# A change to a kernel

A Trainium2 kernel in Tile for eight cores. Each change is traced through the code before it is run; then its result is given, and at the end why.

## The inputs

From the reference program:

~~~python
kernel_name = 'mk_conv_seq_d2_conv_nchw256_8379a1'
_drawn_inputs = setup_float32
def setup_float32(seed: int = 0):
    np.random.seed(seed)
    _w = jnp.asarray
    def _rec_inputs():
        import jax
        import jax.numpy as jnp
        _gk = jax.random.key(0)
        x = -0.0002928 + 1 * jax.random.normal(jax.random.fold_in(_gk, 1), (4, 256, 64, 64), jnp.float32)
        return x
    x = _rec_inputs()
    def _L0_conv_setup():
        import jax, jax.numpy as jnp
        import numpy as np
        from jax import lax
        B, C, H, W = (4, 256, 64, 64)
        DN = ('NCHW', 'OIHW', 'NCHW')
        key = jax.random.key(0)
        k1, k2, k3, k4, k5 = jax.random.split(key, 5)
        x = jax.random.normal(k1, (B, C, H, W), dtype=jnp.float32)
        w1 = jax.random.normal(k2, (128, C, 7, 7), dtype=jnp.float32) * 0.02
        b1 = jax.random.normal(k3, (128,), dtype=jnp.float32) * 0.02
        w2 = jax.random.normal(k4, (49, 128, 1, 1), dtype=jnp.float32) * 0.02
        b2 = jax.random.normal(k5, (49,), dtype=jnp.float32) * 0.02
        return {'x': x, 'w1': w1, 'b1': b1, 'w2': w2, 'b2': b2}
    _L0_conv_all = _L0_conv_setup()
    _L0_conv_in = {k: v for k, v in _L0_conv_all.items() if k in ('w1', 'b1', 'w2', 'b2', )}
    del _L0_conv_all
    def _L1_conv_setup():
        import jax, jax.numpy as jnp
        import numpy as np
        LN_EPS = 1e-05
        key = jax.random.key(0)
        k0, k1, k2, k3, k4 = jax.random.split(key, 5)
        B_, F_, H_, T_ = (8, 256, 64, 512)
        S = 32
        x = jax.random.normal(k0, (B_, F_, H_, T_), dtype=jnp.float32)
        A = 0.1 * jax.random.normal(k1, (S, S), dtype=jnp.float32)
        Bvec = 0.1 * jax.random.normal(k2, (S,), dtype=jnp.float32)
        Cmat = 0.1 * jax.random.normal(k3, (S, F_), dtype=jnp.float32)
        D = 0.1 * jax.random.normal(k4, (F_,), dtype=jnp.float32)
        ln_w = jnp.ones((F_,), dtype=jnp.float32)
        ln_b = jnp.zeros((F_,), dtype=jnp.float32)
        return {'x': x, 'A': A, 'Bvec': Bvec, 'Cmat': Cmat, 'D': D, 'ln_w': ln_w, 'ln_b': ln_b}
    _L1_conv_all = _L1_conv_setup()
    _L1_conv_in = {k: v for k, v in _L1_conv_all.items() if k in ('A', 'Bvec', 'Cmat', 'D', 'ln_w', 'ln_b', )}
    del _L1_conv_all
    return {
        "x": x,
        "L0_conv_w1": _L0_conv_in["w1"],
        "L0_conv_b1": _L0_conv_in["b1"],
        "L0_conv_w2": _L0_conv_in["w2"],
        "L0_conv_b2": _L0_conv_in["b2"],
        "L1_conv_A": _L1_conv_in["A"],
        "L1_conv_Bvec": _L1_conv_in["Bvec"],
        "L1_conv_Cmat": _L1_conv_in["Cmat"],
        "L1_conv_D": _L1_conv_in["D"],
        "L1_conv_ln_w": _L1_conv_in["ln_w"],
        "L1_conv_ln_b": _L1_conv_in["ln_b"],
    }
def setup_float32(seed=0):
    import zlib
    import numpy as np
    out = dict(_drawn_inputs(seed))
    spreads = {'L1_conv_ln_w': (1.0, 0.2), 'L1_conv_ln_b': (0.0, 0.1)}
    factors = {'L0_conv_b1': 8.0, 'L0_conv_b2': 3.067}
    for name, (base, spread) in spreads.items():
        noise = np.random.default_rng([zlib.crc32(name.encode()), seed]).standard_normal(out[name].shape)
        drawn = base * np.exp(spread * noise) if base else spread * noise
        out[name] = jnp.asarray(drawn.astype(out[name].dtype))
    for name, factor in factors.items():
        out[name] = (out[name] * factor).astype(out[name].dtype)
    return out
def setup_inputs():
    return {k: jnp.asarray(v).astype(jnp.bfloat16) for k, v in setup_float32(0).items()}
~~~

## The kernel

This version passes the check below.

~~~python
import numpy as np
import ml_dtypes
import concourse.bass as bass
from concourse import mybir
from concourse.libnrt import PhysicalAddress
from concourse.replica_groups import logical_to_physical_core_id
from concourse.kernels.custom_comms.operand import get_peer_info
BF = mybir.dt.bfloat16
F32 = mybir.dt.float32
ACT = mybir.ActivationFunctionType
ALU = mybir.AluOpType
AX = mybir.AxisListType
ET = mybir.EngineType
NCH = 4
KB = 22
KS = 140
def input_shard_spec():
    return {"x": (("core_a", "core_b"), None, None, None)}
def _constants():
    bf = ml_dtypes.bfloat16
    p = np.arange(128)
    w = p // 4
    ident = np.eye(128, dtype=np.float32)
    rotm = np.zeros((128, 7, 128), np.float32)
    for k in range(7):
        rotm[p, k, p] = (w % 7 == k)
    cols = np.arange(35)
    band = (np.abs(cols[None, :] - w[:, None]) <= 3).astype(np.float32)
    return np.concatenate([ident, rotm.reshape(128, -1), band], axis=1).astype(bf)
def kernel(tc, ins, outs):
    nc = tc.nc
    out = outs[0]
    x, w1, b1 = ins["x"], ins["L0_conv_w1"], ins["L0_conv_b1"]
    w2, b2 = ins["L0_conv_w2"], ins["L0_conv_b2"]
    A, Bv, Cm = ins["L1_conv_A"], ins["L1_conv_Bvec"], ins["L1_conv_Cmat"]
    Dv, lw, lb = ins["L1_conv_D"], ins["L1_conv_ln_w"], ins["L1_conv_ln_b"]
    cst_d = nc.inline_tensor(_constants(), name="k_consts")
    half = nc.sync.snap(nc.sync.partition_id() % 2)
    pools = []
    def pool(name, bufs=1, psum=False):
        cm = (tc.psum_pool if psum else tc.sbuf_pool)(name=name, bufs=bufs)
        pools.append(cm)
        return cm.__enter__()
    cst = pool("cst")
    big = pool("big")
    w1p = tc.sbuf_pool(name="w1p", bufs=1)
    w1pool = w1p.__enter__()
    recv = big.tile([128, NCH, 7, 2, 512], BF, name="recv")
    with tc.collective(replica_groups=[list(range(8))], shared_outs=[recv[:]], sems=NCH) as cc:
        xn = big.tile([128, 2, 48, 64], BF, name="xn")
        nc.gpsimd.memset(xn[:, :, 0:6, :], 0.0)
        nc.gpsimd.memset(xn[:, :, 38:48, :], 0.0)
        xsrc = x[0].rearrange("(h c) r w -> c h r w", h=2)
        for h in range(2):
            nc.sync.dma_start(out=xn[:, h, bass.ds(6 - 6 * half, 38), :],
                              in_=xsrc[:, h, bass.ds(26 * half, 38), :])
        consts = cst.tile([128, 128 + 896 + 35], BF, name="consts")
        nc.scalar.dma_start(out=consts[:], in_=cst_d[:, :])
        ident = consts[:, 0:128]
        band = consts[:, 1024:1059]
        def rotm(k):
            return consts[:, 128 + 128 * k:256 + 128 * k]
        w2n = cst.tile([49, 128], BF, name="w2n")
        nc.scalar.dma_start(out=w2n[:], in_=w2.rearrange("o c a b -> o (c a b)"))
        b1t = cst.tile([128, 1], BF, name="b1t")
        nc.scalar.dma_start(out=b1t[:], in_=b1.rearrange("(c a) -> c a", a=1))
        b2t = cst.tile([1, 49], BF, name="b2t")
        nc.scalar.dma_start(out=b2t[:], in_=b2.rearrange("(a c) -> a c", a=1))
        w1t = w1pool.tile([128, 256, 49], BF, name="w1t")
        w1s = w1.rearrange("o c a b -> o c (a b)")
        for q in range(4):
            nc.sync.dma_start(out=w1t[:, 64 * q:64 * q + 64, :], in_=w1s[:, 64 * q:64 * q + 64, :])
        An = cst.tile([32, 32], BF, name="An")
        nc.scalar.dma_start(out=An[:], in_=A[:, :])
        Bb = cst.tile([32, 1], BF, name="Bb")
        nc.scalar.dma_start(out=Bb[:], in_=Bv.rearrange("(c a) -> c a", a=1))
        Cb = cst.tile([32, 256], BF, name="Cb")
        nc.scalar.dma_start(out=Cb[:], in_=Cm[:, :])
        Dbc = cst.tile([128, 256], BF, name="Dbc")
        nc.scalar.dma_start(out=Dbc[:], in_=Dv.rearrange("(a c) -> a c", a=1).broadcast_to([128, 256]))
        lnb16 = cst.tile([128, 2, 2], BF, name="lnb16")
        nc.scalar.dma_start(out=lnb16[:, 0, :], in_=lw.rearrange("(h c) -> c h", h=2))
        nc.scalar.dma_start(out=lnb16[:, 1, :], in_=lb.rearrange("(h c) -> c h", h=2))
        ln = cst.tile([128, 2, 2], F32, name="ln")
        nc.vector.tensor_copy(ln[:], lnb16[:])
        ones = cst.tile([1, 128], BF, name="ones")
        nc.vector.memset(ones[:], 1.0)
        xi = big.tile([128, 2, KB * KS + 12], BF, name="xi")
        nc.gpsimd.memset(xi[:, :, 0:12], 0.0)
        nc.gpsimd.memset(xi[:, :, 12:12 + KB * KS].rearrange("p h (k f) -> p h k f", f=KS)[:, :, :, 128:140], 0.0)
        xd = big.tile([128, 2, 2, 24, 64], BF, name="xd")
        xT = [big.tile([128, 6 if d == 0 else 5, 2, 2, 256], BF, name=f"xT{d}") for d in range(4)]
        for h in range(2):
            for s in range(2):
                nc.vector.tensor_copy(
                    xd[:, h, s], xn[:, h].rearrange("p (k s) w -> p k s w", s=2)[:, :, s, :])
        for h in range(2):
            dst = xi[:, h, 12:12 + KB * KS].rearrange("p (k f) -> p k f", f=KS)[:, :, 0:128]
            dst = dst.rearrange("p k (w s) -> p k s w", s=2)
            src = xn[:, h, 0:44].rearrange("p (k s) w -> p k s w", s=2)
            for s in range(2):
                eng = nc.vector if s == 0 else nc.gpsimd
                eng.tensor_copy(dst[:, :, s], src[:, :, s])
        W = big.tile([128, 2, 7, 7, 49], BF, name="W")
        with tc.psum_pool(name="pre", bufs=2) as pre:
            for a in range(6):
                pt = pre.tile([128, 2, 2, 256], BF, name="pt")
                for s in range(2):
                    for e in range(2):
                        for h in range(2):
                            flat = xd[:, h, s].rearrange("p k w -> p (k w)")
                            nc.tensor.transpose(pt[:, s, e, 128 * h:128 * h + 128],
                                                flat[:, 256 * a + e:256 * a + 256:2], ident)
                if a % 2:
                    nc.vector.tensor_copy(xT[0][:, a], pt[:])
                else:
                    nc.scalar.copy(xT[0][:, a], pt[:])
            for d in range(1, 4):
                nc.scalar.dma_start(out=xT[d][0:128 - 32 * d], in_=xT[0][32 * d:128, 0:5])
                nc.scalar.dma_start(out=xT[d][128 - 32 * d:128], in_=xT[0][0:32 * d, 1:6])
            w2T = cst.tile([128, 49], BF, name="w2T")
            pw = pre.tile([128, 49], BF, name="pw", tag="pt")
            nc.tensor.transpose(pw[:], w2n[:], ident[0:49, 0:49])
            nc.vector.tensor_copy(w2T[:], pw[:])
            pb = pre.tile([1, 49], F32, name="pb", tag="pt")
            nc.tensor.matmul(pb[:], b1t[:], w2T[:], start=True, stop=True)
            bs = cst.tile([1, 49], F32, name="bs")
            nc.vector.tensor_tensor(bs[:], pb[:], b2t[:], ALU.add)
            bhi = cst.tile([1, 4, 49], BF, name="bhi")
            blo = cst.tile([1, 4, 49], BF, name="blo")
            bh1 = cst.tile([1, 49], BF, name="bh1")
            nc.vector.tensor_copy(bh1[:], bs[:])
            for m in range(4):
                nc.vector.tensor_copy(bhi[:, m], bh1[:])
                nc.vector.tensor_tensor(blo[:, m], bs[:], bh1[:], ALU.subtract)
            n = 0
            for h in range(2):
                for v in range(7):
                    pf = pre.tile([128, 7, 49], F32, name="pf")
                    for u in range(7):
                        nc.tensor.matmul(pf[:, 6 - u], w1t[:, 128 * h:128 * h + 128, 7 * u + v], w2T[:],
                                         start=True, stop=True)
                    if n % 2:
                        nc.vector.tensor_copy(W[:, h, v], pf[:])
                    else:
                        nc.scalar.copy(W[:, h, v], pf[:])
                    n += 1
            P = cst.tile([32, 6, 32], F32, name="P")
            Q = cst.tile([32, 6, 32], F32, name="Q")
            S = cst.tile([32, 64], F32, name="S")
            pa = pre.tile([32, 32], BF, name="pa", tag="ps")
            nc.tensor.transpose(pa[:], An[:], ident[0:32, 0:32])
            nc.vector.tensor_copy(P[:, 0], An[:])
            nc.vector.tensor_copy(Q[:, 0], pa[:])
            nc.vector.tensor_copy(S[:, 0:1], Bb[:])
            for i in range(6):
                n = 1 << i
                pS = pre.tile([32, 96], F32, name="pS", tag="ps")
                nc.tensor.matmul(pS[:, 0:n], Q[:, i], S[:, 0:n], start=True, stop=True)
                nc.vector.tensor_scalar(S[:, n:2 * n], pS[:, 0:n], S[:, n - 1:n], None, ALU.add)
                if i < 5:
                    nc.tensor.matmul(pS[:, 32:64], Q[:, i], P[:, i], start=True, stop=True)
                    nc.tensor.matmul(pS[:, 64:96], P[:, i], Q[:, i], start=True, stop=True)
                    nc.vector.tensor_copy(P[:, i + 1], pS[:, 32:64])
                    nc.vector.tensor_copy(Q[:, i + 1], pS[:, 64:96])
            Sp = cst.tile([32, 2, 2, 32], F32, name="Sp")
            Cf = cst.tile([32, 256], F32, name="Cf")
            nc.vector.tensor_copy(Cf[:], Cb[:])
            for s in range(2):
                nc.vector.tensor_copy(Sp[:, s], S[:].rearrange("p (w e) -> p e w", e=2))
            py = pre.tile([128, 256], F32, name="py", tag="ps")
            nc.tensor.matmul(py[:], Sp[:].rearrange("p s e w -> p (s e w)"), Cf[:], start=True, stop=True)
            yc = cst.tile([128, 256], BF, name="yc")
            nc.vector.tensor_copy(yc[:], py[:])
        w1p.__exit__(None, None, None)
        wk = pool("wk", 2)
        plg = pool("plg", 3, True)
        prt = pool("prt", 1, True)
        pbt = pool("pbt", 1, True)
        po = pool("po", 2, True)
        pfin = pool("pfin", 1, True)
        obs = []
        lgs = {}
        def conv_step(k):
            lo, hi = max(0, k - 3), min(15, k + 3)
            segs = []
            m = lo
            while m <= hi:
                e = min(hi, 4 * (m // 4) + 3)
                segs.append((m // 4, m, e))
                m = e + 1
            for ch, _, _ in segs:
                if ch not in lgs:
                    lgs[ch] = plg.tile([128, 4, 49], F32, name="lg")
                    nc.tensor.matmul(lgs[ch][:], ones[:], bhi[:], start=True, stop=False, skip_group_check=True)
                    nc.tensor.matmul(lgs[ch][:], ones[:], blo[:], start=False, stop=False, skip_group_check=True)
            for h in range(2):
                for v in range(7):
                    base = (k + 3) * KS + 4 * v
                    st = xi[:, h, base:base + 128]
                    for ch, m0, m1 in segs:
                        i0 = m0 - k + 3
                        nc.tensor.matmul(lgs[ch][:, m0 - 4 * ch:m1 - 4 * ch + 1], st,
                                         W[:, h, v, i0:i0 + m1 - m0 + 1],
                                         start=False, stop=(h == 1 and v == 6 and k == m1 + 3),
                                         skip_group_check=True)
        I32 = mybir.dt.int32
        def rsqrt(dst, var, n):
            ve = wk.tile([128, n, 1], F32, name="ve")
            nc.vector.tensor_scalar(ve[:], var, 1e-5, None, ALU.add)
            hi = wk.tile([128, n, 1], I32, name="hi")
            nc.vector.tensor_scalar(hi[:], ve[:].bitcast(I32), 1, None, ALU.logical_shift_right)
            nc.vector.tensor_scalar(dst.bitcast(I32), hi[:], -1.0, float(0x5F3759DF), ALU.mult, ALU.add)
            t = wk.tile([128, n, 1], F32, name="t")
            for _ in range(3):
                nc.vector.tensor_tensor(t[:], dst, dst, ALU.mult)
                nc.vector.scalar_tensor_tensor(t[:], t[:], -0.5, ve[:], ALU.mult, ALU.mult)
                nc.vector.scalar_tensor_tensor(dst, t[:], 1.5, dst, ALU.add, ALU.mult)
        def post(ch):
            lg = lgs[ch]
            mx = wk.tile([128, 4], F32, name="mx")
            nc.vector.tensor_reduce(mx[:], lg[:], AX.X, ALU.max)
            sh = wk.tile([128, 4, 49], F32, name="sh")
            nc.vector.tensor_tensor(sh[:], lg[:], mx[:].unsqueeze(2).broadcast_to([128, 4, 49]), ALU.subtract)
            e2 = wk.tile([128, 28, 2, 7], BF, name="e2")
            shv = sh[:].rearrange("p m (u v) -> p (m u) v", v=7)
            nc.scalar.activation(e2[:], shv.unsqueeze(2).broadcast_to([128, 28, 2, 7]), ACT.Exp)
            sm = wk.tile([128, 4], F32, name="sm")
            e2m = e2[:].rearrange("p (m u) d v -> p m u d v", m=4)
            nc.vector.tensor_reduce(sm[:], e2m[:, :, :, 0, :], AX.XY, ALU.add)
            rs = wk.tile([128, 4], F32, name="rs")
            nc.vector.reciprocal(rs[:], sm[:])
            en = wk.tile([128, 28, 14], BF, name="en")
            nc.vector.tensor_tensor(en[:].rearrange("p (m u) f -> p m (u f)", m=4),
                                    e2[:].rearrange("p (m u) d v -> p m (u d v)", m=4),
                                    rs[:].unsqueeze(2).broadcast_to([128, 4, 98]), ALU.mult)
            pr = prt.tile([128, 28, 7], F32, name="pr")
            for kp in range(7):
                c = (3 - kp) % 7
                nc.tensor.matmul(pr[:], rotm(kp), en[:, :, c:c + 7], start=kp == 0, stop=kp == 6)
            BT = wk.tile([128, 28, 32], BF, name="BT")
            nc.vector.tensor_tensor(
                BT[:, :, 0:28].rearrange("p a (j r) -> p a j r", r=7),
                pr[:].unsqueeze(2).broadcast_to([128, 28, 4, 7]),
                band[:, 0:28].rearrange("p (j r) -> p j r", r=7).unsqueeze(1).broadcast_to([128, 28, 4, 7]),
                ALU.mult)
            nc.vector.tensor_tensor(
                BT[:, :, 28:32], pr[:, :, 0:4],
                band[:, 28:32].unsqueeze(1).broadcast_to([128, 28, 4]), ALU.mult)
            pB = pbt.tile([128, 2, 4, 128], BF, name="pB")
            BTm = BT[:].rearrange("p (m u) w -> p m (u w)", m=4)
            for m in range(4):
                nc.tensor.transpose(pB[:, 0, m], BTm[:, m, 0:128], ident)
            for m in range(4):
                nc.tensor.transpose(pB[0:96, 1, m], BTm[:, m, 128:224], ident)
            Bs = wk.tile([128, 2, 4, 128], BF, name="Bs")
            nc.scalar.copy(Bs[:, 0], pB[:, 0])
            nc.vector.tensor_copy(Bs[0:96, 1], pB[0:96, 1])
            pF = pfin.tile([128, 2, 4, 128], BF, name="pF")
            ob = big.tile([128, 2, 512], BF, name=f"ob{ch}")
            obs.append(ob)
            y = wk.tile([128, 4, 256], BF, name="y")
            st = wk.tile([128, 4, 6], F32, name="st")
            mv = wk.tile([128, 4, 2], F32, name="mv")
            for j in range(2):
                o = po.tile([128, 2, 256], F32, name="o")
                for mm in range(2):
                    m = 2 * j + mm
                    for K, kt in ((128, 0), (96, 1)):
                        for s in range(2):
                            for e in range(2):
                                q = 32 * (2 * s + e)
                                nc.tensor.matmul(o[q:q + 32, mm], Bs[0:K, kt, m, 2 * e + s::4],
                                                 xT[m][0:K, ch + kt, s, e], start=kt == 0, stop=kt == 1,
                                                 tile_position=(0, q))
                z = wk.tile([128, 2, 256], BF, name="z")
                nc.vector.tensor_tensor(z[:], o[:], Dbc[:].unsqueeze(1).broadcast_to([128, 2, 256]), ALU.mult)
                nc.vector.tensor_tensor(z[:], z[:], yc[:].unsqueeze(1).broadcast_to([128, 2, 256]), ALU.add)
                g = wk.tile([128, 2, 256], BF, name="g")
                nc.scalar.activation(g[:], z[:], ACT.Gelu)
                nc.vector.tensor_tensor(y[:, 2 * j:2 * j + 2], o[:], g[:], ALU.add)
                for mm in range(2):
                    nc.vector.bn_stats(st[:, 2 * j + mm], y[:, 2 * j + mm])
                    nc.vector.bn_aggr(mv[:, 2 * j + mm], st[:, 2 * j + mm])
            rstd = wk.tile([128, 4, 1], F32, name="rstd")
            rsqrt(rstd[:], mv[:, :, 1:2], 4)
            yn = wk.tile([128, 4, 256], BF, name="yn")
            for m in range(4):
                nc.vector.tensor_scalar(yn[:, m], y[:, m], mv[:, m, 0:1], rstd[:, m], ALU.subtract, ALU.mult)
                for h in range(2):
                    nc.tensor.transpose(pF[:, h, m], yn[:, m, 128 * h:128 * h + 128], ident)
            for h in range(2):
                dst = ob[:, h].rearrange("p (r w e) -> p r e w", r=8, e=2)
                srcv = pF[:, h].rearrange("p m (s e w) -> p (m s) e w", s=2, e=2)
                nc.scalar.activation(dst, srcv, ACT.Identity, bias=ln[:, 1, h:h + 1], scale=ln[:, 0, h:h + 1])
        for k in range(-3, 19):
            conv_step(k)
            if k >= 6 and (k - 6) % 4 == 0:
                post((k - 6) // 4)
        for arm in tc.SwitchCoreId(engines=[ET.Pool, ET.SP], n=128):
            rank = arm.logical % 8
            base = arm.logical - rank
            def pa(r):
                return PhysicalAddress.from_phys(logical_to_physical_core_id(base + r, arm.node_id_4), node_id=arm.node_id_4)
            if rank:
                to = get_peer_info(pa(rank), pa(0))
                for ch in range(NCH):
                    cc.remote_dma(recv[:, ch, rank - 1], obs[ch][:], remote_sem=cc.sems[ch],
                                  pid=to.peer_pid, routing_id=to.peer_routing_id, dma_engine_mask=to.peer_dma_mask)
            else:
                cc.wait_entry_barrier(synchronizes=[recv[:]])
                def store(r, ch, src):
                    b, hf = r // 2, r % 2
                    dst = out[b].rearrange("(h c) r w -> c h (r w)", h=2)
                    dst = dst[:, :, (32 * hf + 8 * ch) * 64:(32 * hf + 8 * ch + 8) * 64]
                    nc.sync.dma_start(out=dst, in_=src)
                for ch in range(NCH):
                    store(0, ch, obs[ch][:])
                    total = sum(bin(get_peer_info(pa(r), pa(0)).peer_dma_mask).count("1") for r in range(1, 8))
                    cc.wait_inc(cc.sems[ch], total, acquire=[recv[:, ch]])
                    for r in range(1, 8):
                        store(r, ch, recv[:, ch, r - 1])
    for cm in reversed(pools):
        cm.__exit__(None, None, None)
~~~

## The check

Each version is built for the chip and then run in the instruction-level simulator with its race detector on. The run must end, and the outputs must be finite and agree with the reference within bounds. A version can fail by a data race, a semaphore race, a deadlock, NaN or inf, wrong values, a read of memory that it has not written, or a refusal by the build. The simulator fills memory that was never written with NaN and refuses most reads of bytes that still belong to an earlier tile. Tile gives a tile its slot at its first write; tiles of one tag take their slots in the order in which the code first writes them, while other ready work may be reordered; a deadlock over slots is found when the kernel is built.

## Change 1, to the kernel above

~~~diff
--- before.py
+++ after.py
@@ -11,11 +11,13 @@
 ALU = mybir.AluOpType
 AX = mybir.AxisListType
 ET = mybir.EngineType
-NCH = 4
+CHUNKS = ((0, 4), (4, 4), (8, 4), (12, 4))
+NCH = len(CHUNKS)
 KB = 22
 KS = 140
 def input_shard_spec():
-    return {"x": (("core_a", "core_b"), None, None, None)}
+    return {"x": (("core_a", "core_b"), None, None, None),
+            "L0_conv_w1": (None, ("core_a", "core_b", "hbm"), None, None)}
 def _constants():
     bf = ml_dtypes.bfloat16
     p = np.arange(128)
@@ -45,31 +47,33 @@
     big = pool("big")
     w1p = tc.sbuf_pool(name="w1p", bufs=1)
     w1pool = w1p.__enter__()
-    recv = big.tile([128, NCH, 7, 2, 512], BF, name="recv")
-    with tc.collective(replica_groups=[list(range(8))], shared_outs=[recv[:]], sems=NCH) as cc:
-        xn = big.tile([128, 2, 48, 64], BF, name="xn")
-        nc.gpsimd.memset(xn[:, :, 0:6, :], 0.0)
-        nc.gpsimd.memset(xn[:, :, 38:48, :], 0.0)
-        xsrc = x[0].rearrange("(h c) r w -> c h r w", h=2)
-        for h in range(2):
-            nc.sync.dma_start(out=xn[:, h, bass.ds(6 - 6 * half, 38), :],
-                              in_=xsrc[:, h, bass.ds(26 * half, 38), :])
+    recv = [big.tile([128, 7, 2, 128 * n], BF, name=f"recv{i}") for i, (_, n) in enumerate(CHUNKS)]
+    W = big.tile([128, 2, 7, 7, 49], BF, name="W")
+    with tc.collective(replica_groups=[list(range(8))], shared_outs=[W[:]] + [t[:] for t in recv],
+                       sems=NCH + 1) as cc:
+        w2n = cst.tile([49, 128], BF, name="w2n")
+        nc.scalar.dma_start(out=w2n[:], in_=w2.rearrange("o c a b -> o (c a b)"))
+        w1t = w1pool.tile([128, 32, 49], BF, name="w1t")
+        nc.sync.dma_start(out=w1t[:], in_=w1.rearrange("o c a b -> o c (a b)"))
         consts = cst.tile([128, 128 + 896 + 35], BF, name="consts")
         nc.scalar.dma_start(out=consts[:], in_=cst_d[:, :])
         ident = consts[:, 0:128]
         band = consts[:, 1024:1059]
+        xn = big.tile([128, 2, 48, 64], BF, name="xn")
+        nc.gpsimd.memset(xn[:, :, 0:6, :], 0.0)
+        nc.gpsimd.memset(xn[:, :, 38:48, :], 0.0)
+        xsrc = x[0].rearrange("(r h j) y w -> h r j y w", h=2, j=16)
+        for h in range(2):
+            for r in range(8):
+                pass
+            nc.sync.dma_start(out=xn[:, h, bass.ds(6 - 6 * half, 38), :],
+                              in_=xsrc[h][:, :, bass.ds(26 * half, 38), :])
         def rotm(k):
             return consts[:, 128 + 128 * k:256 + 128 * k]
-        w2n = cst.tile([49, 128], BF, name="w2n")
-        nc.scalar.dma_start(out=w2n[:], in_=w2.rearrange("o c a b -> o (c a b)"))
         b1t = cst.tile([128, 1], BF, name="b1t")
         nc.scalar.dma_start(out=b1t[:], in_=b1.rearrange("(c a) -> c a", a=1))
         b2t = cst.tile([1, 49], BF, name="b2t")
         nc.scalar.dma_start(out=b2t[:], in_=b2.rearrange("(a c) -> a c", a=1))
-        w1t = w1pool.tile([128, 256, 49], BF, name="w1t")
-        w1s = w1.rearrange("o c a b -> o c (a b)")
-        for q in range(4):
-            nc.sync.dma_start(out=w1t[:, 64 * q:64 * q + 64, :], in_=w1s[:, 64 * q:64 * q + 64, :])
         An = cst.tile([32, 32], BF, name="An")
         nc.scalar.dma_start(out=An[:], in_=A[:, :])
         Bb = cst.tile([32, 1], BF, name="Bb")
@@ -81,27 +85,41 @@
         lnb16 = cst.tile([128, 2, 2], BF, name="lnb16")
         nc.scalar.dma_start(out=lnb16[:, 0, :], in_=lw.rearrange("(h c) -> c h", h=2))
         nc.scalar.dma_start(out=lnb16[:, 1, :], in_=lb.rearrange("(h c) -> c h", h=2))
+        ones = cst.tile([1, 128], BF, name="ones")
+        nc.vector.memset(ones[:], 1.0)
+        w2T = cst.tile([128, 49], BF, name="w2T")
+        F = w1pool.tile([32, 7, 7, 49], BF, name="F")
+        with tc.psum_pool(name="pfold", bufs=1) as pfp:
+            pw = pfp.tile([128, 49], BF, name="pw")
+            nc.tensor.transpose(pw[:], w2n[:], ident[0:49, 0:49])
+            nc.vector.tensor_copy(w2T[:], pw[:])
+            for v in range(7):
+                pf = pfp.tile([32, 7, 49], F32, name="pf", bufs=7)
+                for u in range(7):
+                    nc.tensor.matmul(pf[:, 6 - u], w1t[:, :, 7 * u + v], w2T[:], start=True, stop=True)
+                if v % 2:
+                    nc.vector.tensor_copy(F[:, v], pf[:])
+                else:
+                    nc.scalar.copy(F[:, v], pf[:])
+        got = cc.remote_dma_broadcast_einops(
+            W[:].rearrange("p h v u o -> p h (v u o)"), F[:].rearrange("p v u o -> p (v u o)"),
+            remote_sem=cc.sems[NCH], rearrange=None, repeat="R (h j) f -> S (R j) h f", sizes={"h": 2})
         ln = cst.tile([128, 2, 2], F32, name="ln")
         nc.vector.tensor_copy(ln[:], lnb16[:])
-        ones = cst.tile([1, 128], BF, name="ones")
-        nc.vector.memset(ones[:], 1.0)
         xi = big.tile([128, 2, KB * KS + 12], BF, name="xi")
         nc.gpsimd.memset(xi[:, :, 0:12], 0.0)
         nc.gpsimd.memset(xi[:, :, 12:12 + KB * KS].rearrange("p h (k f) -> p h k f", f=KS)[:, :, :, 128:140], 0.0)
         xd = big.tile([128, 2, 2, 24, 64], BF, name="xd")
         xT = [big.tile([128, 6 if d == 0 else 5, 2, 2, 256], BF, name=f"xT{d}") for d in range(4)]
         for h in range(2):
-            for s in range(2):
-                nc.vector.tensor_copy(
-                    xd[:, h, s], xn[:, h].rearrange("p (k s) w -> p k s w", s=2)[:, :, s, :])
-        for h in range(2):
             dst = xi[:, h, 12:12 + KB * KS].rearrange("p (k f) -> p k f", f=KS)[:, :, 0:128]
             dst = dst.rearrange("p k (w s) -> p k s w", s=2)
             src = xn[:, h, 0:44].rearrange("p (k s) w -> p k s w", s=2)
+            nc.vector.tensor_copy(dst[:, :, 0], src[:, :, 0])
+            nc.scalar.copy(dst[:, :, 1], src[:, :, 1])
             for s in range(2):
-                eng = nc.vector if s == 0 else nc.gpsimd
-                eng.tensor_copy(dst[:, :, s], src[:, :, s])
-        W = big.tile([128, 2, 7, 7, 49], BF, name="W")
+                nc.gpsimd.tensor_copy(
+                    xd[:, h, s], xn[:, h].rearrange("p (k s) w -> p k s w", s=2)[:, :, s, :])
         with tc.psum_pool(name="pre", bufs=2) as pre:
             for a in range(6):
                 pt = pre.tile([128, 2, 2, 256], BF, name="pt")
@@ -111,17 +129,16 @@
                             flat = xd[:, h, s].rearrange("p k w -> p (k w)")
                             nc.tensor.transpose(pt[:, s, e, 128 * h:128 * h + 128],
                                                 flat[:, 256 * a + e:256 * a + 256:2], ident)
-                if a % 2:
-                    nc.vector.tensor_copy(xT[0][:, a], pt[:])
-                else:
-                    nc.scalar.copy(xT[0][:, a], pt[:])
+                for h in range(2):
+                    dst = xT[0][:, a].rearrange("p s e (r h j) -> p (s e) r h j", h=2, j=16)[:, :, :, h]
+                    src = pt[:].rearrange("p s e (h r j) -> p (s e) h r j", h=2, j=16)[:, :, h]
+                    if h:
+                        nc.vector.tensor_copy(dst, src)
+                    else:
+                        nc.scalar.copy(dst, src)
             for d in range(1, 4):
                 nc.scalar.dma_start(out=xT[d][0:128 - 32 * d], in_=xT[0][32 * d:128, 0:5])
                 nc.scalar.dma_start(out=xT[d][128 - 32 * d:128], in_=xT[0][0:32 * d, 1:6])
-            w2T = cst.tile([128, 49], BF, name="w2T")
-            pw = pre.tile([128, 49], BF, name="pw", tag="pt")
-            nc.tensor.transpose(pw[:], w2n[:], ident[0:49, 0:49])
-            nc.vector.tensor_copy(w2T[:], pw[:])
             pb = pre.tile([1, 49], F32, name="pb", tag="pt")
             nc.tensor.matmul(pb[:], b1t[:], w2T[:], start=True, stop=True)
             bs = cst.tile([1, 49], F32, name="bs")
@@ -133,18 +150,6 @@
             for m in range(4):
                 nc.vector.tensor_copy(bhi[:, m], bh1[:])
                 nc.vector.tensor_tensor(blo[:, m], bs[:], bh1[:], ALU.subtract)
-            n = 0
-            for h in range(2):
-                for v in range(7):
-                    pf = pre.tile([128, 7, 49], F32, name="pf")
-                    for u in range(7):
-                        nc.tensor.matmul(pf[:, 6 - u], w1t[:, 128 * h:128 * h + 128, 7 * u + v], w2T[:],
-                                         start=True, stop=True)
-                    if n % 2:
-                        nc.vector.tensor_copy(W[:, h, v], pf[:])
-                    else:
-                        nc.scalar.copy(W[:, h, v], pf[:])
-                    n += 1
             P = cst.tile([32, 6, 32], F32, name="P")
             Q = cst.tile([32, 6, 32], F32, name="Q")
             S = cst.tile([32, 64], F32, name="S")
@@ -172,153 +177,163 @@
             nc.tensor.matmul(py[:], Sp[:].rearrange("p s e w -> p (s e w)"), Cf[:], start=True, stop=True)
             yc = cst.tile([128, 256], BF, name="yc")
             nc.vector.tensor_copy(yc[:], py[:])
+        cc.wait_inc(cc.sems[NCH], got, acquire=[W[:]])
         w1p.__exit__(None, None, None)
         wk = pool("wk", 2)
         plg = pool("plg", 3, True)
-        prt = pool("prt", 1, True)
-        pbt = pool("pbt", 1, True)
-        po = pool("po", 2, True)
-        pfin = pool("pfin", 1, True)
+        pms = pool("pms", 2, True)
+        po = pool("po", 3, True)
         obs = []
         lgs = {}
+        chunk_of = {m: i for i, (m0, n) in enumerate(CHUNKS) for m in range(m0, m0 + n)}
         def conv_step(k):
             lo, hi = max(0, k - 3), min(15, k + 3)
             segs = []
-            m = lo
-            while m <= hi:
-                e = min(hi, 4 * (m // 4) + 3)
-                segs.append((m // 4, m, e))
-                m = e + 1
+            for m in range(lo, hi + 1):
+                if segs and segs[-1][0] == chunk_of[m]:
+                    segs[-1][2] = m
+                else:
+                    segs.append([chunk_of[m], m, m])
             for ch, _, _ in segs:
                 if ch not in lgs:
-                    lgs[ch] = plg.tile([128, 4, 49], F32, name="lg")
-                    nc.tensor.matmul(lgs[ch][:], ones[:], bhi[:], start=True, stop=False, skip_group_check=True)
-                    nc.tensor.matmul(lgs[ch][:], ones[:], blo[:], start=False, stop=False, skip_group_check=True)
+                    n = CHUNKS[ch][1]
+                    lgs[ch] = plg.tile([128, n, 49], F32, name="lg")
+                    nc.tensor.matmul(lgs[ch][:], ones[:], bhi[:, 0:n], start=True, stop=False, skip_group_check=True)
+                    nc.tensor.matmul(lgs[ch][:], ones[:], blo[:, 0:n], start=False, stop=False, skip_group_check=True)
             for h in range(2):
                 for v in range(7):
                     base = (k + 3) * KS + 4 * v
                     st = xi[:, h, base:base + 128]
                     for ch, m0, m1 in segs:
                         i0 = m0 - k + 3
-                        nc.tensor.matmul(lgs[ch][:, m0 - 4 * ch:m1 - 4 * ch + 1], st,
+                        c0 = CHUNKS[ch][0]
+                        nc.tensor.matmul(lgs[ch][:, m0 - c0:m1 - c0 + 1], st,
                                          W[:, h, v, i0:i0 + m1 - m0 + 1],
-                                         start=False, stop=(h == 1 and v == 6 and k == m1 + 3),
+                                         start=False, stop=(h == 1 and v == 6 and k == c0 + CHUNKS[ch][1] + 2),
                                          skip_group_check=True)
-        I32 = mybir.dt.int32
-        def rsqrt(dst, var, n):
-            ve = wk.tile([128, n, 1], F32, name="ve")
-            nc.vector.tensor_scalar(ve[:], var, 1e-5, None, ALU.add)
-            hi = wk.tile([128, n, 1], I32, name="hi")
-            nc.vector.tensor_scalar(hi[:], ve[:].bitcast(I32), 1, None, ALU.logical_shift_right)
-            nc.vector.tensor_scalar(dst.bitcast(I32), hi[:], -1.0, float(0x5F3759DF), ALU.mult, ALU.add)
-            t = wk.tile([128, n, 1], F32, name="t")
-            for _ in range(3):
-                nc.vector.tensor_tensor(t[:], dst, dst, ALU.mult)
-                nc.vector.scalar_tensor_tensor(t[:], t[:], -0.5, ve[:], ALU.mult, ALU.mult)
-                nc.vector.scalar_tensor_tensor(dst, t[:], 1.5, dst, ALU.add, ALU.mult)
         def post(ch):
+            c0, n = CHUNKS[ch]
+            a = 7 * n
             lg = lgs[ch]
-            mx = wk.tile([128, 4], F32, name="mx")
+            mx = wk.tile([128, n], F32, name="mx")
             nc.vector.tensor_reduce(mx[:], lg[:], AX.X, ALU.max)
-            sh = wk.tile([128, 4, 49], F32, name="sh")
-            nc.vector.tensor_tensor(sh[:], lg[:], mx[:].unsqueeze(2).broadcast_to([128, 4, 49]), ALU.subtract)
-            e2 = wk.tile([128, 28, 2, 7], BF, name="e2")
-            shv = sh[:].rearrange("p m (u v) -> p (m u) v", v=7)
-            nc.scalar.activation(e2[:], shv.unsqueeze(2).broadcast_to([128, 28, 2, 7]), ACT.Exp)
-            sm = wk.tile([128, 4], F32, name="sm")
-            e2m = e2[:].rearrange("p (m u) d v -> p m u d v", m=4)
-            nc.vector.tensor_reduce(sm[:], e2m[:, :, :, 0, :], AX.XY, ALU.add)
-            rs = wk.tile([128, 4], F32, name="rs")
+            sh = wk.tile([128, n, 49], F32, name="sh")
+            nc.vector.tensor_tensor(sh[:], lg[:], mx[:].unsqueeze(2).broadcast_to([128, n, 49]), ALU.subtract)
+            ex = wk.tile([128, n, 49], BF, name="ex")
+            nc.scalar.activation(ex[:], sh[:], ACT.Exp)
+            sm = wk.tile([128, n], F32, name="sm")
+            nc.vector.tensor_reduce(sm[:], ex[:], AX.X, ALU.add)
+            rs = wk.tile([128, n], F32, name="rs")
             nc.vector.reciprocal(rs[:], sm[:])
-            en = wk.tile([128, 28, 14], BF, name="en")
-            nc.vector.tensor_tensor(en[:].rearrange("p (m u) f -> p m (u f)", m=4),
-                                    e2[:].rearrange("p (m u) d v -> p m (u d v)", m=4),
-                                    rs[:].unsqueeze(2).broadcast_to([128, 4, 98]), ALU.mult)
-            pr = prt.tile([128, 28, 7], F32, name="pr")
-            for kp in range(7):
+            en = wk.tile([128, n, 49], BF, name="en")
+            nc.vector.tensor_tensor(en[:], ex[:], rs[:].unsqueeze(2).broadcast_to([128, n, 49]), ALU.mult)
+            env = en[:].rearrange("p m (u v) -> p (m u) v", v=7)
+            pr = pms.tile([128, a, 7], F32, name="pr", tag="ms")
+            for i, kp in enumerate((3, 0, 1, 2, 4, 5, 6)):
                 c = (3 - kp) % 7
-                nc.tensor.matmul(pr[:], rotm(kp), en[:, :, c:c + 7], start=kp == 0, stop=kp == 6)
-            BT = wk.tile([128, 28, 32], BF, name="BT")
+                kw = dict(start=i == 0, skip_group_check=True)
+                nc.tensor.matmul(pr[:, :, 0:7 - c], rotm(kp), env[:, :, c:7], stop=i == 6 and c == 0, **kw)
+                if c:
+                    nc.tensor.matmul(pr[:, :, 7 - c:7], rotm(kp), env[:, :, 0:c], stop=i == 6, **kw)
+            BT = wk.tile([128, a, 32], BF, name="BT")
             nc.vector.tensor_tensor(
                 BT[:, :, 0:28].rearrange("p a (j r) -> p a j r", r=7),
-                pr[:].unsqueeze(2).broadcast_to([128, 28, 4, 7]),
-                band[:, 0:28].rearrange("p (j r) -> p j r", r=7).unsqueeze(1).broadcast_to([128, 28, 4, 7]),
+                pr[:].unsqueeze(2).broadcast_to([128, a, 4, 7]),
+                band[:, 0:28].rearrange("p (j r) -> p j r", r=7).unsqueeze(1).broadcast_to([128, a, 4, 7]),
                 ALU.mult)
             nc.vector.tensor_tensor(
                 BT[:, :, 28:32], pr[:, :, 0:4],
-                band[:, 28:32].unsqueeze(1).broadcast_to([128, 28, 4]), ALU.mult)
-            pB = pbt.tile([128, 2, 4, 128], BF, name="pB")
-            BTm = BT[:].rearrange("p (m u) w -> p m (u w)", m=4)
-            for m in range(4):
+                band[:, 28:32].unsqueeze(1).broadcast_to([128, a, 4]), ALU.mult)
+            pB = pms.tile([128, 2, n, 128], BF, name="pB", tag="ms")
+            BTm = BT[:].rearrange("p (m u) w -> p m (u w)", m=n)
+            for m in range(n):
                 nc.tensor.transpose(pB[:, 0, m], BTm[:, m, 0:128], ident)
-            for m in range(4):
+            for m in range(n):
                 nc.tensor.transpose(pB[0:96, 1, m], BTm[:, m, 128:224], ident)
-            Bs = wk.tile([128, 2, 4, 128], BF, name="Bs")
+            Bs = wk.tile([128, 2, n, 128], BF, name="Bs")
             nc.scalar.copy(Bs[:, 0], pB[:, 0])
             nc.vector.tensor_copy(Bs[0:96, 1], pB[0:96, 1])
-            pF = pfin.tile([128, 2, 4, 128], BF, name="pF")
-            ob = big.tile([128, 2, 512], BF, name=f"ob{ch}")
+            ob = big.tile([128, 2, 128 * n], BF, name=f"ob{ch}")
             obs.append(ob)
-            y = wk.tile([128, 4, 256], BF, name="y")
-            st = wk.tile([128, 4, 6], F32, name="st")
-            mv = wk.tile([128, 4, 2], F32, name="mv")
-            for j in range(2):
+            st = wk.tile([128, n, 6], F32, name="st")
+            mv = wk.tile([128, n, 2], F32, name="mv")
+            os = []
+            for j in range(n // 2):
                 o = po.tile([128, 2, 256], F32, name="o")
+                os.append(o)
                 for mm in range(2):
                     m = 2 * j + mm
+                    q4, d = (c0 + m) // 4, (c0 + m) % 4
                     for K, kt in ((128, 0), (96, 1)):
                         for s in range(2):
                             for e in range(2):
                                 q = 32 * (2 * s + e)
                                 nc.tensor.matmul(o[q:q + 32, mm], Bs[0:K, kt, m, 2 * e + s::4],
-                                                 xT[m][0:K, ch + kt, s, e], start=kt == 0, stop=kt == 1,
-                                                 tile_position=(0, q))
+                                                 xT[d][0:K, q4 + kt, s, e], start=kt == 0 and mm == 0,
+                                                 stop=False, skip_group_check=True, tile_position=(0, q))
                 z = wk.tile([128, 2, 256], BF, name="z")
                 nc.vector.tensor_tensor(z[:], o[:], Dbc[:].unsqueeze(1).broadcast_to([128, 2, 256]), ALU.mult)
                 nc.vector.tensor_tensor(z[:], z[:], yc[:].unsqueeze(1).broadcast_to([128, 2, 256]), ALU.add)
                 g = wk.tile([128, 2, 256], BF, name="g")
                 nc.scalar.activation(g[:], z[:], ACT.Gelu)
-                nc.vector.tensor_tensor(y[:, 2 * j:2 * j + 2], o[:], g[:], ALU.add)
+                nc.tensor.matmul(o[:], ident, g[:], start=False, stop=True, skip_group_check=True)
                 for mm in range(2):
-                    nc.vector.bn_stats(st[:, 2 * j + mm], y[:, 2 * j + mm])
+                    nc.vector.bn_stats(st[:, 2 * j + mm], o[:, mm])
                     nc.vector.bn_aggr(mv[:, 2 * j + mm], st[:, 2 * j + mm])
-            rstd = wk.tile([128, 4, 1], F32, name="rstd")
-            rsqrt(rstd[:], mv[:, :, 1:2], 4)
-            yn = wk.tile([128, 4, 256], BF, name="yn")
-            for m in range(4):
-                nc.vector.tensor_scalar(yn[:, m], y[:, m], mv[:, m, 0:1], rstd[:, m], ALU.subtract, ALU.mult)
+            rstd = wk.tile([128, n, 1], F32, name="rstd")
+            nc.gpsimd.tensor_scalar(rstd[:], mv[:, :, 1:2], 1e-5, -0.5, ALU.add, ALU.pow)
+            nm = wk.tile([128, n, 1], F32, name="nm")
+            nc.vector.scalar_tensor_tensor(nm[:], mv[:, :, 0:1], -1.0, rstd[:], ALU.mult, ALU.mult)
+            yn = wk.tile([128, n, 256], BF, name="yn")
+            pF = pms.tile([128, 2, n, 128], BF, name="pF", tag="ms")
+            for m in range(n):
+                om = os[m // 2][:, m % 2]
+                if m % 2:
+                    nc.vector.tensor_scalar(yn[:, m], om, mv[:, m, 0:1], rstd[:, m], ALU.subtract, ALU.mult)
+                else:
+                    nc.scalar.activation(yn[:, m], om, ACT.Identity, bias=nm[:, m], scale=rstd[:, m])
                 for h in range(2):
                     nc.tensor.transpose(pF[:, h, m], yn[:, m, 128 * h:128 * h + 128], ident)
             for h in range(2):
-                dst = ob[:, h].rearrange("p (r w e) -> p r e w", r=8, e=2)
+                dst = ob[:, h].rearrange("p (r w e) -> p r e w", r=2 * n, e=2)
                 srcv = pF[:, h].rearrange("p m (s e w) -> p (m s) e w", s=2, e=2)
-                nc.scalar.activation(dst, srcv, ACT.Identity, bias=ln[:, 1, h:h + 1], scale=ln[:, 0, h:h + 1])
+                if h:
+                    nc.vector.tensor_scalar(dst, srcv, ln[:, 0, h:h + 1], ln[:, 1, h:h + 1], ALU.mult, ALU.add)
+                else:
+                    nc.scalar.activation(dst, srcv, ACT.Identity, bias=ln[:, 1, h:h + 1], scale=ln[:, 0, h:h + 1])
+        def gather(ch):
+            for arm in tc.SwitchCoreId(engines=[ET.Pool, ET.SP], n=128):
+                rank = arm.logical % 8
+                base = arm.logical - rank
+                def pa(r):
+                    return PhysicalAddress.from_phys(logical_to_physical_core_id(base + r, arm.node_id_4),
+                                                     node_id=arm.node_id_4)
+                def store(r, i, src):
+                    c0, n = CHUNKS[i]
+                    dst = out[r // 2].rearrange("(h c) y w -> c h (y w)", h=2)
+                    row = 32 * (r % 2) + 2 * c0
+                    nc.sync.dma_start(out=dst[:, :, row * 64:(row + 2 * n) * 64], in_=src)
+                if rank:
+                    if ch < NCH:
+                        to = get_peer_info(pa(rank), pa(0))
+                        cc.remote_dma(recv[ch][:, rank - 1], obs[ch][:], remote_sem=cc.sems[ch],
+                                      pid=to.peer_pid, routing_id=to.peer_routing_id,
+                                      dma_engine_mask=to.peer_dma_mask)
+                else:
+                    if ch:
+                        total = sum(bin(get_peer_info(pa(r), pa(0)).peer_dma_mask).count("1") for r in range(1, 8))
+                        cc.wait_inc(cc.sems[ch - 1], total, acquire=[recv[ch - 1][:]])
+                    if ch < NCH:
+                        store(0, ch, obs[ch][:])
+                    if ch:
+                        for r in range(1, 8):
+                            store(r, ch - 1, recv[ch - 1][:, r - 1])
         for k in range(-3, 19):
             conv_step(k)
-            if k >= 6 and (k - 6) % 4 == 0:
-                post((k - 6) // 4)
-        for arm in tc.SwitchCoreId(engines=[ET.Pool, ET.SP], n=128):
-            rank = arm.logical % 8
-            base = arm.logical - rank
-            def pa(r):
-                return PhysicalAddress.from_phys(logical_to_physical_core_id(base + r, arm.node_id_4), node_id=arm.node_id_4)
-            if rank:
-                to = get_peer_info(pa(rank), pa(0))
-                for ch in range(NCH):
-                    cc.remote_dma(recv[:, ch, rank - 1], obs[ch][:], remote_sem=cc.sems[ch],
-                                  pid=to.peer_pid, routing_id=to.peer_routing_id, dma_engine_mask=to.peer_dma_mask)
-            else:
-                cc.wait_entry_barrier(synchronizes=[recv[:]])
-                def store(r, ch, src):
-                    b, hf = r // 2, r % 2
-                    dst = out[b].rearrange("(h c) r w -> c h (r w)", h=2)
-                    dst = dst[:, :, (32 * hf + 8 * ch) * 64:(32 * hf + 8 * ch + 8) * 64]
-                    nc.sync.dma_start(out=dst, in_=src)
-                for ch in range(NCH):
-                    store(0, ch, obs[ch][:])
-                    total = sum(bin(get_peer_info(pa(r), pa(0)).peer_dma_mask).count("1") for r in range(1, 8))
-                    cc.wait_inc(cc.sems[ch], total, acquire=[recv[:, ch]])
-                    for r in range(1, 8):
-                        store(r, ch, recv[:, ch, r - 1])
+            for i, (m0, n) in enumerate(CHUNKS):
+                if k == m0 + n + 2:
+                    post(i)
+                    gather(i)
+        gather(NCH)
     for cm in reversed(pools):
         cm.__exit__(None, None, None)
~~~

### Trace

1. The diff, in order.
   - `CHUNKS`, `NCH = 4`, and a shard spec for `L0_conv_w1` on its channel axis: 256/8 = 32 channels per core.
   - `recv` becomes four tiles `[128,7,2,512]`. `W` moves up and becomes a shared output. There are five semaphores.
   - `w1t` is now `[128,32,49]`. `xn` is loaded in a permuted channel order through a 4-dim source.
   - A `pfold` PSUM pool, tile `F` and `cc.remote_dma_broadcast_einops` replace the local fold into `W`.
   - Most of the `xi`/`xd` copies change engine. The `xT[0]` evacuation undoes the permutation.
   - `cc.wait_inc(cc.sems[NCH], got, acquire=[W[:]])` is added before `w1p` closes.
   - PSUM pools become `plg` 3, `pms` 2, `po` 3.
   - `post`: split `pr` matmuls, identity matmul adding `g` into `o`, `pow` on Pool, normalisation read from PSUM.
   - `gather(ch)` runs after each `post`. `wait_entry_barrier` is removed.

2. Channel order. Is the contraction between `xi` and `W` still paired? `x[0].rearrange("(r h j) y w -> h r j y w", h=2, j=16)` puts channel 32r+16h+j at partition 16r+j, half h. Rank R holds channels 32R..32R+31, so `F` row 16h+j is channel 32R+16h+j. `"R (h j) f -> S (R j) h f"` places it at partition 16R+j, half h. For channel 77 (r=2, h=0, j=13) both give partition 45, half 0. The free order also agrees: `F[:, v]` holds `pf[:, 6-u]`, as `W[:, h, v]` did. Shard order: `x` splits four batches by (core_a, core_b), and the stores use `r // 2` for the batch and `r % 2` for the half, so hbm is the minor axis, matching the new tuple.

3. The `xn` load. The destination is `[128,38,64]`, the source `[8,16,38,64]`. Counts: 128·38·64 = 311296 and 8·16·38·64 = 311296. The walk orders agree, with partition 16r+j. Would the builder demand identical shapes? No printed line decides that. The Trainium skill's DMA page only takes the engine count from each side's slowest dim, and partitions on the SBUF side come from dim 0 alone, which holds here. The empty `for r in range(8): pass` emits nothing. This remains a residual build doubt.

4. `xT[0]`. `pt[:, s, e, 128h:128h+128]` is (h r j). `dst` is `(r h j)[:, :, :, h]`, shape `[128,4,8,16]`; `src` is `(h r j)[:, :, h]`, also `[128,4,8,16]`. The pair h=0,1 fills all 256 columns in natural channel order, which `Dbc`, `yc` and the output's `(h c)` use. ScalarE and VectorE both read one bank of `pt`, and Tile orders same-bank pairs within a tile.

5. PSUM space. `pfold`: `pw` 1 bank plus `pf` 7 banks (7·49·4 = 1372 B each) = 8, closed before `pre`. `pre`: tags `pt` and `ps`, two each = 4. Main: 3+2+3 = 8. `pB` and `pF` are 2·4·128·2 = 2048 B, one bank; `o` is 2·256·4 = 2048 B.

6. Slot cycles. `pms` order is `pr`, `pB`, `pF` per chunk. `pB` ends at `Bs`, which needs no `pF`; `pF` reuses `pr`'s slot after `BT`. In `po`, two `o` tiles stay held until `yn`, and the third slot lets the next chunk start. In `plg`, chunk 2 starts at k=5, chunk 0 posts at k=6, chunk 3 starts at k=9: three live. No cycle.

7. The split `pr`. i=0 is kp=3, c=0: one start matmul over all seven columns. kp=0, c=3: columns 0:4 take `env[3:7]`, columns 4:7 take `env[0:3]`. kp=6, c=4: columns 0:3 take `env[4:7]`, columns 3:7 take `env[0:4]`. That equals the former doubled read. Stop lands on the last matmul only, which moves no data; the Trainium skill's PSUM page says `last_mm` behaves as no flag.

8. `o` accumulation. Does `start=kt == 0 and mm == 0` lose anything? The PSUM page says a start clears bits over the bank by written quadrant. At mm=0, kt=0 each quadrant q = 0, 32, 64, 96 is cleared once and columns 0:256 written; kt=1 adds. At mm=1, kt=0 the bits of 256:512 are clear, so it overwrites; kt=1 adds. The identity matmul finds all bits set and adds `g` to 512 columns × 128 partitions. `z` reads `o` before that add and `g` depends on `z`, so the order follows from data. `bn_stats` reads `o` afterwards. This is the former y, unrounded.

9. Operands. Pool's `tensor_scalar` reads and writes SBUF only (`mv`, `rstd`), giving (var+1e-5)^-0.5. `nm` = −mean·rstd, so the activation gives (o−mean)·rstd, as the VectorE branch does. `ln` scale and bias keep their indices 0 and 1. `scalar.copy` and the Pool `xd` copies stay in SBUF, with `xn` loaded and memset first. `ones` and `w2T` are written before use.

10. Is `W` read before arrival? `conv_step` comes after `wait_inc` with `acquire=[W[:]]`, and `got` is the broadcast's own count on a semaphore distinct from 0..3.

11. `F` lives in `w1p`, closed after the wait on `W`, and `wk` may reuse its bytes. That wait counts incoming data, not the completion of outgoing reads of `F`. Does anything hold the slot? Tile's release of a tile depends on all its accessors, and the broadcast takes `F[:]` as its source, so the reuse waits for it.

12. Entry barrier. Formerly rank 0 never sent, so it waited explicitly, while sending ranks wrote no such line. Now every rank broadcasts, rank 0 included, before any `recv` traffic. `recv` tiles sit alone in `big` and are never reused. The implementation is not printed; the pattern is consistent with sends carrying that wait.

13. `gather`. At ch=0 rank 0 only stores its own chunk; at ch=1 it waits on `sems[0]`, acquires `recv[0]`, stores `obs[1]` and rank 1..7's chunk 0; at ch=4 it waits on `sems[3]` and stores chunk 3. Each chunk is sent once and waited for once with the same mask sum. Peers never wait on rank 0 here, so its stall closes no cycle. Rows: 32·(r%2)+2·c0, 8 rows, as before.

14. Weighing. Numerics and slots close. The riskiest new access is the remote read of `F` against `wk`'s reuse, closed by Tile's release on all accessors; next are the barrier left to the broadcast and the unequal `xn` shapes. No certain fault was found, so the forecast is a pass.

Verdict before the run: it passes the check (chance of passing: 75 in 100).

### Result

The version was refused by the build.

~~~text
AssertionError: tensor_scalar on nc.gpsimd: op0=add and op1=pow must each be one of bypass, add, subtract, mult, max, min, is_equal, is_gt, is_ge, is_le, is_lt, the Pool engine's TENSOR_SCALAR op set (neuron-cc: NCC_IXCG966 "Instruction engine check failed (Pool)"; a bit-vector op pair is a Vector-engine-only form there, NCC_IBIR766). not_equal and the bit-vector ops run on nc.vector.tensor_scalar; divide, pow, mod and abs_max on neither engine's tensor_scalar
~~~

## Trying a fix

The message says that `op0=add` and `op1=pow` must each belong to the Pool engine's op set, and that `pow` runs on neither engine's `tensor_scalar`. Change 1 replaced the VectorE `rsqrt` helper by one line in `post`: `nc.gpsimd.tensor_scalar(rstd[:], mv[:, :, 1:2], 1e-5, -0.5, ALU.add, ALU.pow)`. Of its two ops `add` is listed and `pow` is not, so the build stops at the first `post`. Step 9 checked that line's memory and algebra, but not its op. Moving the line to VectorE keeps the refused op. A repair has to supply (var + 1e-5)^-0.5 in `rstd` from allowed ops. The shift, integer seed and three Newton passes of the passing kernel do so at this place. No other printed line uses `pow`.

~~~diff
--- before.py
+++ after.py
@@ -282,5 +282,15 @@
                     nc.vector.bn_aggr(mv[:, 2 * j + mm], st[:, 2 * j + mm])
             rstd = wk.tile([128, n, 1], F32, name="rstd")
-            nc.gpsimd.tensor_scalar(rstd[:], mv[:, :, 1:2], 1e-5, -0.5, ALU.add, ALU.pow)
+            I32 = mybir.dt.int32
+            ve = wk.tile([128, n, 1], F32, name="ve")
+            nc.vector.tensor_scalar(ve[:], mv[:, :, 1:2], 1e-5, None, ALU.add)
+            hi = wk.tile([128, n, 1], I32, name="hi")
+            nc.vector.tensor_scalar(hi[:], ve[:].bitcast(I32), 1, None, ALU.logical_shift_right)
+            nc.vector.tensor_scalar(rstd[:].bitcast(I32), hi[:], -1.0, float(0x5F3759DF), ALU.mult, ALU.add)
+            t = wk.tile([128, n, 1], F32, name="t")
+            for _ in range(3):
+                nc.vector.tensor_tensor(t[:], rstd[:], rstd[:], ALU.mult)
+                nc.vector.scalar_tensor_tensor(t[:], t[:], -0.5, ve[:], ALU.mult, ALU.mult)
+                nc.vector.scalar_tensor_tensor(rstd[:], t[:], 1.5, rstd[:], ALU.add, ALU.mult)
             nm = wk.tile([128, n, 1], F32, name="nm")
             nc.vector.scalar_tensor_tensor(nm[:], mv[:, :, 0:1], -1.0, rstd[:], ALU.mult, ALU.mult)
~~~

The patched lines use only ops that the first kernel built and passed with, on the same shapes, and give the same inverse root. The three added `wk` tiles hold 16 bytes per partition each before padding, so space is no concern. The refusal came while the first `post` was traced, so `gather`, the slots and the whole simulated run remain untested, above all the remote traffic and the read of `o` inside an open group. That leaves a moderate risk. Chance of passing: 77 in 100.

The patched version passed the check.

The run confirms that the refused `pow` was the only fault the check finds; it shows nothing of a chip, on which the patched version was not run. The patch cures the fault: `rstd` is computed from accepted ops. It gives up the change's placement of the inverse root on Pool and puts the helper's steps back on `nc.vector`. The broadcast, the chunked `gather` and the PSUM accumulation all stay.

## Why change 1 failed

The deciding rule comes from the message: an engine's `tensor_scalar` takes only ops from that engine's set, whatever the operands' shapes, memory or order. Before the change the lines were protected because `rsqrt` used only `nc.vector` instructions with accepted ops: a shift, an integer seed, and multiplies and adds.

On a chip. The build refuses this version, so no program exists and nothing reaches a chip.

The trace in hindsight. Step 9 went wrong. It named the very line, "Pool's `tensor_scalar` reads and writes SBUF only (`mv`, `rstd`), giving (var+1e-5)^-0.5", and tested the memory and the arithmetic but not whether that engine's `tensor_scalar` takes the op. The printed code gave a reason to ask: `ALU.pow` appears nowhere in the passing kernel, whose `rsqrt` spends a bit shift, an integer seed and three rounds on the same value. The exact op set appears only in the message.

Step 12 says that the `recv` tiles sit alone in `big`; they do not, since `W`, `xn` and `xi` are there too, though each has a name and so a slot of its own. Step 13 reads the wait as one that rank 0 makes before it stores `obs[1]`, and speaks of its stall. By default `cc.wait_inc` holds no engine: later accesses of the acquired buffer wait for the count, here the stores that read `recv[0]`. Step 14 calls the read of `F` remote, but a broadcast with `repeat=` is a push, so each core's own send reads its `F`. Step 3's build doubt about the `xn` load is answered by the patched version, which keeps it.

To carry over. When a change moves arithmetic to another engine or brings in an ALU op new to the kernel, check each op of the instruction against the set that engine's instruction accepts, as well as its operands' memory and the formula.
